# A change to a kernel

A Trainium2 kernel in raw Bass. Each change is traced through the code before it is run; then its result is given, and at the end why.

## The inputs

The reference program's inputs, by name, type and shape:

~~~text
x: float32 [12500, 256]
src: int32 [200000]
dst: int32 [200000]
edge_weight: float32 [200000]
L0_gnn_W: float32 [256, 256]
L0_gnn_b: float32 [256]
L0_gnn_W1: float32 [256, 256]
L0_gnn_b1: float32 [256]
L0_gnn_W2: float32 [256, 256]
L0_gnn_b2: float32 [256]
L0_mix_w_qkv: float32 [256, 768]
L0_mix_b_qkv: float32 [768]
L0_mix_kln_g: float32 [32]
L0_mix_kln_b: float32 [32]
L0_mix_vln_g: float32 [32]
L0_mix_vln_b: float32 [32]
L0_mix_w1: float32 [256, 256]
L0_mix_b1: float32 [256]
L0_mix_w2: float32 [256, 256]
L0_mix_b2: float32 [256]
L0_ffn_gamma: float32 [256]
L0_ffn_beta: float32 [256]
L0_ffn_Wr: float32 [256, 8]
L0_ffn_br: float32 [8]
L0_ffn_W1: float32 [8, 256, 512]
L0_ffn_b1: float32 [8, 512]
L0_ffn_W2: float32 [8, 512, 256]
L0_ffn_b2: float32 [8, 256]
~~~

## The kernel

This version passes the check below. Parts that the changes do not touch are left out, as marked.

~~~python
from contextlib import ExitStack
import concourse.bass as bass
from concourse import mybir
P = 128
N_NODES, D, N_EDGES = 12500, 256, 200000
HEADS, HEADC = 8, 32
N_EXPERTS, HIDDEN = 8, 512
EPS = 1e-5
DC = D // P
HC = HIDDEN // P
BLOCKS = -(-N_NODES // P)
assert BLOCKS % 2 == 0
# ... lines 13 to 16 left out
STEP_TILES = 16
STEPS = 104
TILES = STEPS * STEP_TILES
TILES_USED = N_EDGES // P + BLOCKS
assert TILES >= TILES_USED
# ... lines 22 to 25 left out
GRANULE = 1 << GRANULE_BITS
LOT = 28
LOTS = EDGE_COLS // LOT
CNT_ROWS = LOT + 2
EARLY_CHUNK, EARLY_CHUNKS = 4, 3
GROUPS_OUT = -(-(LOT * P + BLOCKS * 2 * (GRANULE - 1)) // (GRANULE * P))
# ... lines 32 to 40 left out
assert PIECES * SLOTS_OUT <= 512 and RANK_BANKS <= 6 and TILES * P < GRANULE * NOWHERE // 2 and LOTS <= P // 2
# ... lines 42 to 82 left out
def gps_layer(nc, A, out):
    with ExitStack() as whole:
# ... lines 85 to 87 left out
        def sem(name):
            k.sems.append(nc.alloc_semaphore(name=name))
            return k.sems[-1]
# ... lines 91 to 94 left out
        k.sem, k.phase_done = sem, phase_done
        k.sb = lambda name, shape, dt=F32, ctx=whole: ctx.enter_context(nc.sbuf_tensor(name, shape, dt))
        k.ps = lambda name, shape, ctx: ctx.enter_context(nc.psum_tensor(name, shape, F32))
        k.records, k.granules = [], []
        for r in range(2):
            records = nc.dram_tensor(f"records{r}", [P * TILES // GRANULE, 2 * GRANULE], F32).ap()
            k.granules.append(records)
            k.records.append(records.rearrange("g (r w) -> (g r) w", w=2))
# ... lines 103 to 135 left out
        with ExitStack() as sums:
            k.vsum = k.sb("vsum", [P, DC], F32, sums)
            kv_consts = ExitStack()
            k.acc = k.sb("acc", [P, BLOCKS, D], F32, sums)
            k.logits = k.acc[:, 0:LOGIT_BLOCKS, :].rearrange("p t d -> p (t d)")[:, 0:BLOCKS * N_EXPERTS].rearrange(
# ... lines 141 to 152 left out
            k.places = k.sb("places", [1, TILES], I32, kv_consts)
# ... lines 154 to 157 left out
            k.recs = k.sb("recs", [P, TILES + STEP_TILES, 2], I32, kv_consts)
# ... lines 159 to 168 left out
def sort_phases(k, ctx):
    s = Shared()
    room = k.acc[:, :, :].rearrange("p t d -> p (t d)")
# ... lines 172 to 180 left out
    s.before = lent(LOT * P // 2, BF16).rearrange("p (c e) -> p c e", e=P)
# ... lines 182 to 198 left out
def setup(k, s):
    nc, A = k.nc, k.A
    with ExitStack() as ctx:
# ... lines 202 to 206 left out
        zero = lent(TILES)
# ... lines 208 to 289 left out
        with nc.Block() as block:
            @block.sync
            def _(sp):
# ... lines 293 to 299 left out
                for r in range(2):
                    for half in range(2):
                        sp.dma_start(k.records[r].rearrange("(p t) w -> p (t w)", p=P)[:, half * TILES:(half + 1) * TILES],
# ... lines 303 to 319 left out
            def _(act):
                with nc.allow_non_contiguous_dma(reason="columns of a few hundred words"):
# ... lines 322 to 328 left out
                    for j, v in enumerate((A["vln_g"], A["vln_b"])):
# ... lines 330 to 343 left out
                for w, to in enumerate((gcn_WT, k.wqT)):
# ... lines 345 to 574 left out
                pe.wait_ge(rank_step, 5)
                pe.matmul(ps_cnt[1][:, 64:66], smaller[:, :], tiles_v[:, :], start=True, stop=True).then_inc(starts_done, 1)
                pe.wait_ge(wT_copied, 1)
                for c in range(DC):
                    for j in range(DC):
                        last = pe.matmul(psO[:, c * D:(c + 1) * D], gcn_WT[:, j, c * P:(c + 1) * P], gcn_W1[:, j, :],
                                         start=(j == 0), stop=(j == DC - 1))
                last.then_inc(folded, 1)
                pe.wait_ge(offs, 26)
                pe.matmul(ps_cnt[2][:, 0:LOTS], differ[:, :], shift[:, :], start=True, stop=True).then_inc(diff_done, 1)
                for j in range(2):
                    last = pe.transpose(ps_cnt[3][0:LOTS, j * P:(j + 1) * P], place_part[:, j, :], k.ident[:, :])
                last.then_inc(turned_done, 1)
                pe.matmul(psC[:, 0:P], k.ones[:, :], diag[:, :], start=True, stop=True).then_inc(start_row, 1)
                pe.wait_ge(rank_step, 6)
                pe.matmul(ps_cnt[0][:, 0:P], k.ones[:, :], perm_diag[:, :], start=True, stop=True).then_inc(perm_spread, 1)
                pe.wait_ge(offs, 33)
                for f in range(DC):
                    for j in range(DC):
                        last = pe.matmul(psC[:, 256 + f:257 + f], gcn_W1[:, j, f * P:(f + 1) * P], gcn_b[:, j:j + 1],
                                         start=(j == 0), stop=(j == DC - 1))
                last.then_inc(folded, 1)
                pe.wait_ge(wq_ready, DC)
                for j in range(DC):
                    for c in range(DC):
                        last = pe.transpose(psW[:, j, c * P:(c + 1) * P], wq[:, c, j * P:(j + 1) * P], k.ident[:, :])
                last.then_inc(wT_ready, 1)
N_SMALL_DMAS = 3 + 1 + 2 + 2 + 2 * HEADS_PER_CHUNK + DC * HEADS_PER_CHUNK
def sort_edges(k, s):
    nc, A = k.nc, k.A
    s.taken = s.scratch_from
    ctx = ExitStack()
    with ctx:
        sb = lambda name, shape, dt=F32: k.sb(name, shape, dt, ctx)
        in_lane = s.lent(LOT * P, BF16).rearrange("p (u c l) -> p u c l", u=2, l=P)
        valued = s.lent(PIECES * LOT * SLOTS_OUT, BF16).rearrange("p (u q v c s) -> p u q v c s", u=2, q=SIDES, v=PIECES,
                                                                  s=SLOTS_OUT)
        passed = sb("sort_passed", [P, 2, GROUPS_OUT * P], BF16)
        in_slot = sb("sort_in_slot", [P, LOT, SLOTS_OUT], BF16)
        piece2 = sb("sort_piece2", [P, 2, SIDES, PIECES, SIDE, 2], BF16)
        q = sb("sort_q", [P, LOT])
        others = sb("sort_others", [P, 2, BLOCKS])
        own = sb("sort_own", [P, 1])
        q_i = sb("sort_q_i", [P, LOT], I32)
        lane_i = sb("sort_lane_i", [P, LOT], I32)
        high_i = sb("sort_high_i", [P, LOT], I32)
        low_i = sb("sort_low_i", [P, LOT], I32)
        slot_i = sb("sort_slot_i", [P, LOT], I32)
        lane2 = sb("sort_lane2", [P, LOT, 2], BF16)
        slot2 = sb("sort_slot2", [P, LOT, 2], BF16)
        rec = sb("sort_rec", [P, 2, SLOTS_OUT, 2])
        moved = sb("sort_moved", [P, GROUPS_OUT])
        addr = sb("sort_addr", [P, 2, GROUPS_OUT], I32)
        ps_rank = [k.ps(f"ps_rank{g}", [P, 512], ctx) for g in range(RANK_BANKS)]
        ps_out = k.ps("ps_out", [P, 512], ctx)
        ps_addr = k.ps("ps_addr", [P, 512], ctx)
        OUT = ps_out[:, 0:PIECES * SLOTS_OUT].rearrange("p (v s) -> p v s", v=PIECES)
        MOVED = ps_addr[:, 0:3 * GROUPS_OUT].rearrange("p (g j) -> p g j", j=3)
        scattered = [k.sem(f"scattered{h}") for h in range(2)]
        (same_done, ranked, reduced, q_done, split_done, slot_done, lane2_done, slot2_done, lane_done, eq_done,
         valued_done, piece2_done, passed_done, moved_done, shifted, addr_done, out_done, rec_done, held, own_made, picked,
         act_ranked) = (
            k.sem("sort_" + name) for name in ("same_done ranked reduced q_done split_done slot_done lane2_done slot2_done lane_done "
            "eq_done valued_done piece2_done passed_done moved_done shifted addr_done out_done rec_done held own_made picked "
            "act_ranked").split())
        BY_DVE = RANK_BANKS - BANKS_BY_ACT
        COLS_BY_ACT = RANK_COLS * BANKS_BY_ACT
        REDUCED_CREDIT, PICK_CREDIT, ONE, TWO, VALUED_CREDIT = BY_DVE, COLS_BY_ACT, 1, 2, 2 * SIDES
        SCATTERS = 16 * GROUPS_OUT
        cols = lambda g: range(g * RANK_COLS, min((g + 1) * RANK_COLS, LOT))
        pairs = lambda a: a.rearrange("p (n two) -> p n two", two=2)
        def lots(eng, body):
            for h in range(2):
                body(h, h, 0, 2)
            with eng.Fori(1, LOTS // 2 - 1) as i:
                for h in range(2):
                    body(2 * i + h, h, i, 2)
# ... lines 652 to 658 stand in the diff
                for c in range(EARLY_CHUNKS):
                    for u, at in enumerate(k.naturals(sp, EARLY_CHUNK * c, EARLY_CHUNK)):
# ... lines 661 to 666 stand in the diff
                    pool.wait_ge(rec_done, n + 1 + ONE)
                    pool.wait_ge(addr_done, n + 1)
                    pool.sem_inc(held, 1)
                    for g in range(GROUPS_OUT):
                        pool.indirect_dma_start(
                            out=k.granules[h], out_offset=bass.IndirectOffsetOnAxis(addr[:, h, g:g + 1], 0),
                            in_=rec[:, h, g * GRANULE:(g + 1) * GRANULE, :].rearrange("p s w -> p (s w)"), in_offset=None,
                            bounds_check=P * TILES // GRANULE - 1, oob_is_err=False,
                            compute_op=ALU.add).then_inc(scattered[h], 16)
                lots(pool, body)
                for h in range(2):
                    pool.wait_ge(scattered[h], SCATTERS * (LOTS // 2))
            @block.scalar
            def _(act):
                act.wait_ge(own_made, 1)
                def picks(n, h):
                    act.wait_ge(q_done, n + ONE)
                    for g in range(BANKS_BY_ACT):
                        act.wait_ge(act_ranked, BANKS_BY_ACT * n + g + 1)
                        for m in cols(g):
                            at = (m - cols(g).start) * BLOCKS
                            act.wait_ge(picked, COLS_BY_ACT * n + m - 1 + PICK_CREDIT)
                            last = act.activation(others[:, (m + h) % 2, :], ps_rank[g][:, at:at + BLOCKS], ACT.Relu, bias=own[:, :],
                                                  accum_out=q[:, m:m + 1])
                            last.then_inc(picked, 1)
                picks(0, 0)
                def body(n, h, i, left):
                    act.wait_ge(valued_done, SIDES * (n - 1) + VALUED_CREDIT)
                    for side in range(SIDES):
                        act.activation(piece2[:, h, side, :, :, :],
                                       s.pieces[:, :, bass.ds(n * LOT + side * SIDE, SIDE)].unsqueeze(3).to_broadcast(
                                           [P, PIECES, SIDE, 2]), ACT.Copy).then_inc(piece2_done, 1)
                    act.wait_ge(moved_done, n - 1 + TWO)
                    act.activation(passed[:, h, :], s.granule, ACT.Sign, bias=s.not_yet[:, bass.ds(n, 1)]).then_inc(passed_done, 1)
                    if left > 0:
                        picks(n + 1, 1 - h)
                lots(act, body)
            @block.vector
            def _(dve):
                dve.memset(own[:, :], -SAME).then_inc(own_made, 1)
                dve.sem_inc(reduced, REDUCED_CREDIT)
                dve.sem_inc(picked, PICK_CREDIT)
                dve.sem_inc(q_done, ONE)
                dve.sem_inc(valued_done, VALUED_CREDIT)
                dve.sem_inc(rec_done, ONE)
                dve.sem_inc(shifted, ONE)
                def positions(n):
                    for g in range(BANKS_BY_ACT, RANK_BANKS):
                        c = cols(g)
                        dve.wait_ge(ranked, BY_DVE * n + g - BANKS_BY_ACT + 1)
                        dve.tensor_reduce(q[:, c.start:c.stop],
                                          ps_rank[g][:, 0:BLOCKS * len(c)].rearrange("p (c b) -> p c b", b=BLOCKS),
                                          AX.X, ALU.max).then_inc(reduced, 1)
                    dve.wait_ge(reduced, BY_DVE * n + BY_DVE + REDUCED_CREDIT)
                    dve.wait_ge(picked, COLS_BY_ACT * n + COLS_BY_ACT + PICK_CREDIT)
                    dve.tensor_copy(q_i[:, :], q[:, :]).then_inc(q_done, 1)
                    dve.wait_ge(q_done, n + 1 + ONE)
                    dve.tensor_scalar(lane_i[:, :], q_i[:, :], GRANULE_BITS, P - 1, ALU.arith_shift_right,
                                      ALU.bitwise_and).then_inc(split_done, 1)
                    dve.tensor_scalar(high_i[:, :], q_i[:, :], 7, GROUP_MASK, ALU.arith_shift_right,
                                      ALU.bitwise_and).then_inc(split_done, 1)
                    dve.tensor_scalar(low_i[:, :], q_i[:, :], GRANULE - 1, None, ALU.bitwise_and).then_inc(split_done, 1)
                    dve.wait_ge(split_done, 3 * n + 3)
                    dve.tensor_tensor(slot_i[:, :], high_i[:, :], low_i[:, :], ALU.bitwise_or).then_inc(slot_done, 1)
                    dve.tensor_copy(lane2[:, :, :], lane_i[:, :].unsqueeze(2).to_broadcast([P, LOT, 2])).then_inc(lane2_done, 1)
                    dve.wait_ge(slot_done, n + 1)
                    dve.tensor_copy(slot2[:, :, :], slot_i[:, :].unsqueeze(2).to_broadcast([P, LOT, 2])).then_inc(slot2_done, 1)
                def routes(n, h):
                    dve.wait_ge(lane2_done, n + 1)
                    dve.tensor_tensor(in_lane[:, h, :, :].rearrange("p c (l two) -> p c l two", two=2),
                                      pairs(s.iota_b).unsqueeze(1).to_broadcast([P, LOT, P // 2, 2]),
                                      lane2[:, :, :].unsqueeze(2).to_broadcast([P, LOT, P // 2, 2]),
                                      ALU.is_equal).then_inc(lane_done, 1)
                    dve.wait_ge(slot2_done, n + 1)
                    dve.tensor_tensor(in_slot[:, :, :].rearrange("p c (s two) -> p c s two", two=2),
                                      pairs(s.iota_b[:, 0:SLOTS_OUT]).unsqueeze(1).to_broadcast([P, LOT, SLOTS_OUT // 2, 2]),
                                      slot2[:, :, :].unsqueeze(2).to_broadcast([P, LOT, SLOTS_OUT // 2, 2]),
# ... lines 744 to 753 left out
                def leave(n, h, i):
                    dve.wait_ge(moved_done, n + 1 + TWO)
                    dve.tensor_reduce(moved[:, :], MOVED, AX.X, ALU.add).then_inc(shifted, 1)
                    start_after(dve, scattered[h], SCATTERS * i)
                    dve.wait_ge(shifted, n + 1 + ONE)
                    dve.tensor_tensor(addr[:, h, :], moved[:, :], s.granule_col, ALU.add).then_inc(addr_done, 1)
                    dve.wait_ge(out_done, n + 1)
# ... lines 761 to 774 left out
            def _(pe):
# ... lines 776 to 798 left out
                def compact(n, h):
                    pe.wait_ge(lane_done, n + 1)
                    pe.wait_ge(rec_done, n + ONE)
                    for c in range(LOT):
                        side, at = c // SIDE, c % SIDE
                        if at == 0:
                            pe.wait_ge(valued_done, SIDES * n + side + 1 + VALUED_CREDIT)
                        last = pe.matmul(OUT, in_lane[:, h, c, :], valued[:, h, side, :, at, :], start=(c == 0),
                                         stop=(c == LOT - 1))
                    last.then_inc(out_done, 1)
                for h in range(2):
                    ranks(h, h)
                def body(n, h, i, left):
                    moves(n, h)
                    compact(n, h)
                    if left > 1:
                        ranks(n + 2, h)
                lots(pe, body)
def degrees_rows_table(k):
    nc, A = k.nc, k.A
    TRIPS = TILES // P
    GROUP = P // 2
    GROUPS_T = 2 * TRIPS
    NORM = EARLY_CHUNK
    NORMS = -(-BLOCKS // NORM)
    LEAD = 3
    ACT_STORES = 8
    HEAD = 2
    X_AHEAD = 9
    OUT_RING = 3
    LATE, LATE_AFTER = 22, 17
    FIRST_GROUPS = 13
    FIRST = FIRST_GROUPS * GROUP
    HIGH, LOW = P // 32, 32
    EW_PIECES = 3
    WIDE = EW_PIECES * HIGH
    HALF_BANK = GROUP // 2
    READY = [BLOCKS * P * j // TILES_USED for j in range(TRIPS)] + [BLOCKS]
    assert TRIPS * P == TILES and HALF_BANK * WIDE <= 512 and HEAD + 1 == LEAD and LEAD + 3 < NORMS <= GROUPS_T + LEAD
    assert all(READY[j + 1] <= NORM * (2 * j + 2 + LEAD) for j in range(TRIPS))
    with ExitStack() as ctx:
        sb = lambda name, shape, dt=F32: k.sb(name, shape, dt, ctx)
        lent = k.acc[:, BLOCKS - 2 * TRIPS:, :].rearrange("p (r g) w -> p r g w", r=2)
        by_tile = [lent[:, r, :, :] for r in range(2)]
        rest = by_tile[0].rearrange("p g w -> p (g w)")[:, 0:TILES]
        rest2 = by_tile[0].rearrange("p g w -> p (g w)")[:, TILES:2 * TILES]
        numbers_from, bias_from = BLOCKS - 3 * TRIPS, BLOCKS - 3 * TRIPS - 4
        numbers = k.acc[:, numbers_from:numbers_from + TRIPS, :].rearrange("p g w -> p (g w)").bitcast(I32)
        high_i, low_i = numbers[:, 0:TILES], numbers[:, TILES:2 * TILES]
        bias_room = k.acc[0:1, bias_from:numbers_from, :].rearrange("p g w -> p (g w)")
        pieces = bias_room[:, 0:2 * D].bitcast(BF16)[:, 0:BIAS_PIECES * D].rearrange("p (v d) -> p v d", d=D)
        bias_rest = bias_room[:, 2 * D:4 * D].rearrange("p (v d) -> p v d", d=D)
        EW = EW_PIECES * 2
        first_ew3 = by_tile[1].rearrange("p g w -> p (g w)")[:, TRIPS * D - FIRST * EW // 2:].bitcast(BF16).rearrange(
            "p (t v two) -> p t v two", v=EW_PIECES, two=2)
        assert NORM * LEAD <= bias_from and 2 * TILES == TRIPS * D and FIRST * EW // 2 <= TRIPS * D and BIAS_PIECES == 3
        assert FIRST * EW // 2 <= (BLOCKS - NORM * LATE) * D and FIRST < TILES
        high2 = sb("rows_high2", [P, TILES, 2], BF16)
        low2 = sb("rows_low2", [P, TILES, 2], BF16)
        last_ew3 = sb("rows_ew3", [P, TILES - FIRST, EW_PIECES, 2], BF16)
        iota_b = sb("rows_iota_b16", [P, LOW], BF16)
        tile_col_i = sb("rows_tile_col_i", [P, TRIPS], I32)
        tile_col = sb("rows_tile_col", [P, TRIPS])
        begun = sb("rows_begun", [P, BLOCKS + 1])
        of_block = sb("rows_of_block", [P, 2, BLOCKS])
        at_high = sb("rows_at_high", [P, GROUP, HIGH], BF16)
        at_low = sb("rows_at_low", [P, 2, GROUP, LOW], BF16)
        weighted = sb("rows_weighted", [P, 2, GROUP, EW_PIECES, HIGH], BF16)
        kept = sb("rows_kept", [LOW, 2, HIGH, P])
        tile_degT = sb("rows_tile_degT", [P, P])
        deg = sb("rows_deg", [P, BLOCKS])
        guarded = sb("rows_guarded", [P, BLOCKS])
        skip = sb("rows_skip", [P, 2, NORM, D])
        stats = sb("rows_stats", [P, 2, NORM, 6])
        mv = sb("rows_mv", [P, BLOCKS, 2])
        std = sb("rows_std", [P, BLOCKS])
        rstd = sb("rows_rstd", [P, BLOCKS])
        shift = sb("rows_shift", [P, BLOCKS])
        up1 = sb("rows_up1", [P, BLOCKS])
        ps_T = [k.ps(f"ps_rows_T{r}", [P, 512], ctx) for r in range(2)]
# ... lines 879 to 885 stand in the diff
        table_out, bias_put, bias_cut = k.sem("rows_table_out"), k.sem("rows_bias_put"), k.sem("rows_bias_cut")
        (iota_made, const_done, joined, turned, unturned, loc_done, two_done, piece_done, rest_done, deg_begun,
         high_done, low_done, weighted_done, tile_summed, tile_kept, gathered, gathered_kept, block_summed, deg_added,
         guarded_done, root_done, inverse_done, dinv_done, act_scaled, dve_scaled, stats_done, mv_done, std_done, rstd_done,
         shift_done, xn_done, skip_done, up_done, begun_done, of_block_done, spread_done) = (
            k.sem("rows_" + name) for name in ("iota_made const_done joined turned unturned loc_done two_done piece_done rest_done "
            "deg_begun high_done low_done weighted_done tile_summed tile_kept gathered gathered_kept block_summed deg_added "
            "guarded_done root_done inverse_done dinv_done act_scaled dve_scaled stats_done mv_done std_done rstd_done "
            "shift_done xn_done skip_done up_done begun_done of_block_done spread_done").split())
        x_blocks = A["x"].rearrange("(t p) d -> p t d", p=P)
        xn_blocks = k.xn_dram.rearrange("(t p) d -> p t d", p=P)
        skip_blocks = k.skip_dram.rearrange("(p t) d -> p t d", p=P)
        table_blocks = k.table.rearrange("(t p) d -> p t d", p=P)
        turns = [(w, g) for g in range(0, TRIPS, 4) for w in range(2)]
        span = lambda g: range(g, min(g + 4, TRIPS))
        blocks_of = lambda c: range(NORM * c, min(NORM * c + NORM, BLOCKS))
        loads_of = lambda c: 16 * sum(len(blocks_of(b)) for b in range(c % X_AHEAD, c + 1, X_AHEAD) if b >= EARLY_CHUNKS)
        x = lambda n: k.x_early[:, n, :] if n < NORM * EARLY_CHUNKS else k.acc[:, n, :]
        parts = [(slice(0, FIRST), first_ew3), (slice(FIRST, TILES), last_ew3)]
        pairs = lambda a: a.rearrange("p (n two) -> p n two", two=2)
        ready = lambda j: range(READY[j], READY[j + 1])
        act_share = lambda j: range(READY[j], READY[j] + (len(ready(j)) if j + 1 < TRIPS else len(ready(j)) // 2))
        dve_share = lambda j: range(act_share(j).stop, READY[j + 1])
        act_total = lambda j: sum(len(act_share(i)) for i in range(j + 1))
        dve_total = lambda j: sum(len(dve_share(i)) for i in range(j + 1))
        def stored(eng, j):
            for r in range(OUT_RING):
                chunks = [c for c in range(r, NORMS, OUT_RING) if blocks_of(c).start < READY[j + 1]]
                if chunks:
                    eng.wait_ge(xn_out[r], 16 * len(chunks))
# ... lines 916 to 926 stand in the diff
                        sp.wait_ge(bias_put, 16)
                    if b.stop > numbers_from:
                        sp.wait_ge(spread_done, 2)
                    if b.stop > BLOCKS - 2 * TRIPS:
                        sp.wait_ge(piece_done, 6)
                    if c >= LATE:
                        sp.wait_ge(weighted_done, FIRST_GROUPS)
                    for n, at in zip(b, k.naturals(sp, b.start, len(b))):
                        sp.dma_start(k.acc[:, n:n + 1, :], x_blocks[:, bass.ds(at, 1), :]).then_inc(x_in[c % X_AHEAD], 16)
                def put(c):
                    b = blocks_of(c)
                    start_after(sp, xn_out[c % OUT_RING], 16 * (c // OUT_RING))
                    sp.wait_ge(skip_done, b.stop)
                    sp.dma_start(skip_blocks[:, b.start:b.stop, :], skip[:, c % 2, 0:len(b), :]).then_inc(skip_out[c % 2], 16)
                    sp.wait_ge(xn_done, b.stop)
                    sp.dma_start(xn_blocks[:, b.start:b.stop, :], k.acc[:, b.start:b.stop, :]).then_inc(xn_out[c % OUT_RING], 16)
                def put_table(j):
                    by_sp = ready(j) if j < ACT_STORES else dve_share(j)
                    if not by_sp:
                        return
                    at = k.naturals(sp, by_sp.start, len(by_sp))
                    sp.wait_ge(act_scaled, act_total(j))
                    sp.wait_ge(dve_scaled, dve_total(j))
                    for u, n in enumerate(by_sp):
                        sp.dma_start(table_blocks[:, bass.ds(at[u], 1), :], k.acc[:, n:n + 1, :]).then_inc(table_out, 16)
                for c in range(EARLY_CHUNKS, EARLY_CHUNKS + 2):
                    load(c)
                sp.wait_ge(bias_cut, 2 * BIAS_PIECES)
                sp.dma_start(k.bias3[:, :], pieces[0:1, :, :]).then_inc(bias_put, 16)
                for c in range(EARLY_CHUNKS + 2, X_AHEAD):
                    load(c)
                tabled = 0
                for c in range(NORMS):
                    put(c)
                    if c >= LEAD + 7 and (c - LEAD) % 2 == 1:
                        put_table(tabled)
                        tabled += 1
                    if c + X_AHEAD < LATE:
                        load(c + X_AHEAD)
                    if c == LATE_AFTER:
                        for later in range(LATE, NORMS):
                            load(later)
                for j in range(tabled, TRIPS):
                    put_table(j)
                for r in range(2):
                    sp.wait_ge(skip_out[r], 16 * len(range(r, NORMS, 2)))
                sp.wait_ge(table_out, 16 * BLOCKS)
            @block.gpsimd
            def _(pool):
                pool.iota(tile_col_i[:, :], pattern=[[P, TRIPS]], base=0, channel_multiplier=1).then_inc(iota_made, 1)
                def blocks_of_tiles(j):
                    pool.wait_ge(const_done, 2)
                    start_after(pool, of_block_done, j)
                    pool.tensor_scalar(begun[:, :], k.tile_row[:, :], tile_col[:, j:j + 1], None, ALU.is_le).then_inc(begun_done, 1)
                    pool.wait_ge(begun_done, j + 1)
                    start_after(pool, block_summed, j - 1)
                    pool.tensor_tensor(of_block[:, j % 2, :], begun[:, 0:BLOCKS], begun[:, 1:], ALU.subtract).then_inc(of_block_done, 1)
                def skipped(c):
                    pool.wait_ge(shift_done, c + 1)
                    pool.wait_ge(up_done, c + 1)
                    start_after(pool, skip_out[c % 2], 16 * (c // 2))
                    for u, n in enumerate(blocks_of(c)):
                        pool.tensor_scalar(skip[:, c % 2, u, :], x(n), up1[:, n:n + 1], shift[:, n:n + 1], ALU.mult,
                                           ALU.add).then_inc(skip_done, 1)
                def spread():
                    pool.wait_ge(unturned, len(turns))
                    pool.wait_ge(two_done, 2)
                    pool.wait_ge(const_done, 2)
                    pool.tensor_scalar(high_i, k.recs[:, 0:TILES, 1], 0.0, tile_col[:, 0:1], ALU.is_equal, ALU.mult).then_inc(spread_done, 1)
                for c in range(LEAD):
                    skipped(c)
                spread()
                for c in range(LEAD, NORMS + 6):
                    if (c - LEAD) % 2 == 0 and (c - LEAD) // 2 < TRIPS:
                        blocks_of_tiles((c - LEAD) // 2)
                    if c < NORMS:
                        skipped(c)
            @block.scalar
            def _(act):
# ... lines 1006 to 1009 left out
                def normalised(c):
# ... lines 1011 to 1014 left out
                    for n in b:
                        act.activation(k.acc[:, n, :], x(n), ACT.Identity, scale=rstd[:, n:n + 1],
                                       bias=shift[:, n:n + 1]).then_inc(xn_done, 1)
                ew = k.recs[:, 0:TILES, 1].bitcast(F32)
                def piece(v, of):
                    for part, ew3 in parts:
                        act.activation(ew3[:, :, v, :], of[:, part].unsqueeze(2).to_broadcast([P, part.stop - part.start, 2]),
# ... lines 1022 to 1026 left out
                for n, (w, g) in enumerate(turns):
                    act.wait_ge(turned, n + 1)
                    to = k.recs[:, g * P:span(g).stop * P, w]
                    act.activation(to if w == 0 else to.bitcast(F32), ps_T[n % 2][:, 0:P * len(span(g))],
                                   ACT.Identity).then_inc(unturned, 1)
                act.wait_ge(unturned, len(turns))
                piece(0, ew)
                normalised(HEAD)
                act.wait_ge(rest_done, 2)
                piece(1, rest)
                deviations(LEAD)
                act.wait_ge(rest_done, 4)
                piece(2, rest2)
                deviations(LEAD + 1)
                def keep_sums(j):
                    act.wait_ge(gathered, j + 1)
                    start_after(act, block_summed, j)
                    act.activation(tile_degT[:, :], ps_d[:, 0:P], ACT.Identity).then_inc(gathered_kept, 1)
                def roots(j):
                    cut = slice(READY[j], READY[j + 1])
                    act.wait_ge(guarded_done, j + 1)
                    act.activation(guarded[:, cut], guarded[:, cut], ACT.Sqrt).then_inc(root_done, 1)
                def scaled(j):
                    act.wait_ge(dinv_done, j + 1)
                    stored(act, j)
                    for n in act_share(j):
                        act.activation(k.acc[:, n, :], k.acc[:, n, :], ACT.Copy, scale=k.dinv[:, n:n + 1]).then_inc(act_scaled, 1)
                    if j >= ACT_STORES:
                        at = k.naturals(act, READY[j], len(act_share(j)))
                        act.wait_ge(act_scaled, act_total(j))
                        for u, n in enumerate(act_share(j)):
                            act.dma_start(table_blocks[:, bass.ds(at[u], 1), :], k.acc[:, n:n + 1, :]).then_inc(table_out, 16)
                for g in range(GROUPS_T + 6):
                    c = g + LEAD
                    if c + 2 < NORMS:
                        deviations(c + 2)
                    if g >= 3 and g % 2 == 1 and (g - 3) // 2 < TRIPS:
                        keep_sums((g - 3) // 2)
                    if g >= 5 and g % 2 == 1 and (g - 5) // 2 < TRIPS:
                        roots((g - 5) // 2)
                    if g >= 6 and g % 2 == 0 and (g - 6) // 2 < TRIPS:
                        scaled((g - 6) // 2)
                    if c < NORMS:
                        normalised(c)
            @block.vector
            def _(dve):
                def moments(c):
                    if c >= EARLY_CHUNKS:
                        dve.wait_ge(x_in[c % X_AHEAD], loads_of(c))
                    for u, n in enumerate(blocks_of(c)):
                        dve.bn_stats(stats[:, c % 2, u, :], x(n)).then_inc(stats_done, 1)
                    for u, n in enumerate(blocks_of(c)):
                        dve.wait_ge(stats_done, n + 1)
                        dve.bn_aggr(mv[:, n, :], stats[:, c % 2, u, :]).then_inc(mv_done, 1)
                def inverses(c):
                    at = slice(blocks_of(c).start, blocks_of(c).stop)
                    dve.wait_ge(std_done, c + 1)
                    dve.reciprocal(rstd[:, at], std[:, at]).then_inc(rstd_done, 1)
                    dve.wait_ge(rstd_done, c + 1)
                    dve.tensor_scalar(up1[:, at], rstd[:, at], 1.0, None, ALU.add).then_inc(up_done, 1)
                    dve.scalar_tensor_tensor(out=shift[:, at], in0=mv[:, at, 0], scalar=-1.0, in1=rstd[:, at],
                                             op0=ALU.mult, op1=ALU.mult).then_inc(shift_done, 1)
                def cut_bias():
                    left = k.bias_sum[0:1, :]
                    dve.memset(k.ones3[:, :], 1.0).then_inc(bias_cut, 1)
                    for v in range(BIAS_PIECES):
                        dve.tensor_copy(pieces[:, v, :], left).then_inc(bias_cut, 1)
                        if v + 1 < BIAS_PIECES:
                            dve.wait_ge(bias_cut, 2 * v + 2)
                            dve.tensor_tensor(bias_rest[:, v, :], left, pieces[:, v, :], ALU.subtract).then_inc(bias_cut, 1)
                            dve.wait_ge(bias_cut, 2 * v + 3)
                            left = bias_rest[:, v, :]
                dve.memset(k.recs[:, TILES:, :], 0).then_inc(deg_begun, 1)
                dve.memset(deg[:, :], 1.0).then_inc(deg_begun, 1)
                dve.tensor_copy(iota_b[:, :], k.iota_row[:, 0:LOW]).then_inc(const_done, 1)
                dve.wait_ge(iota_made, 1)
                dve.tensor_copy(tile_col[:, :], tile_col_i[:, :]).then_inc(const_done, 1)
                moments(0)
                moments(1)
                inverses(0)
                cut_bias()
                inverses(1)
                moments(HEAD)
# ... lines 1110 to 1116 stand in the diff
                    part = slice(g * P, span(g).stop * P)
                    if w == 0:
                        dve.wait_ge(unturned, n + 1)
                        dve.tensor_scalar(high_i[:, part], k.recs[:, part, 0], DST_BITS + 5, None,
                                          ALU.logical_shift_right).then_inc(loc_done, 1)
                        dve.tensor_scalar(low_i[:, part], k.recs[:, part, 0], DST_BITS, LOW - 1, ALU.logical_shift_right,
                                          ALU.bitwise_and).then_inc(loc_done, 1)
                dve.wait_ge(loc_done, len(turns))
                dve.tensor_copy(high2[:, :, :], high_i[:, :].unsqueeze(2).to_broadcast([P, TILES, 2])).then_inc(two_done, 1)
                dve.tensor_copy(low2[:, :, :], low_i[:, :].unsqueeze(2).to_broadcast([P, TILES, 2])).then_inc(two_done, 1)
                ew = k.recs[:, 0:TILES, 1].bitcast(F32)
                def rests(v, of, to):
                    for m, (part, ew3) in enumerate(parts):
                        dve.wait_ge(piece_done, 2 * v + m + 1)
                        dve.tensor_tensor(to[:, part], of[:, part], ew3[:, :, v, 0], ALU.subtract).then_inc(rest_done, 1)
                rests(0, ew, rest)
                moments(LEAD)
                rests(1, rest, rest2)
                moments(LEAD + 1)
                inverses(LEAD)
                dve.wait_ge(two_done, 2)
                dve.wait_ge(piece_done, 6)
                def one_hots(g):
                    r = g % 2
                    part = slice(g * GROUP, (g + 1) * GROUP)
                    ew3 = first_ew3[:, part, :, :] if g < FIRST_GROUPS else last_ew3[:, part.start - FIRST:part.stop - FIRST, :, :]
                    start_after(dve, weighted_done, g)
                    dve.tensor_tensor(
                        at_high[:, :, :].rearrange("p t (a two) -> p t a two", two=2),
                        pairs(iota_b[:, 0:HIGH]).unsqueeze(1).to_broadcast([P, GROUP, HIGH // 2, 2]),
                        high2[:, part, :].unsqueeze(2).to_broadcast([P, GROUP, HIGH // 2, 2]), ALU.is_equal).then_inc(high_done, 1)
                    start_after(dve, tile_summed, g - 1)
                    dve.tensor_tensor(
                        at_low[:, r, :, :].rearrange("p t (c two) -> p t c two", two=2),
                        pairs(iota_b).unsqueeze(1).to_broadcast([P, GROUP, LOW // 2, 2]),
                        low2[:, part, :].unsqueeze(2).to_broadcast([P, GROUP, LOW // 2, 2]), ALU.is_equal).then_inc(low_done, 1)
                    dve.wait_ge(high_done, g + 1)
                    dve.tensor_tensor(
                        weighted[:, r, :, :, :].rearrange("p t v (a two) -> p t v a two", two=2),
                        at_high[:, :, :].rearrange("p t (a two) -> p t a two", two=2).unsqueeze(2).to_broadcast(
                            [P, GROUP, EW_PIECES, HIGH // 2, 2]),
                        ew3.unsqueeze(3).to_broadcast([P, GROUP, EW_PIECES, HIGH // 2, 2]),
                        ALU.mult).then_inc(weighted_done, 1)
                def keep(g):
                    j = g // 2
                    dve.wait_ge(tile_summed, g + 1)
                    start_after(dve, gathered, j - 1)
                    for q in range(2):
                        at = g % 2 * GROUP + q * HALF_BANK
                        dve.tensor_reduce(kept[:, j % 2, :, at:at + HALF_BANK],
                                          ps_t[g % 2][q][0:LOW, 0:HALF_BANK * WIDE].rearrange(
                                              "c (t v a) -> c a t v", v=EW_PIECES, a=HIGH), AX.X, ALU.add).then_inc(tile_kept, 1)
                def degrees(j):
                    cut = slice(READY[j], READY[j + 1])
                    dve.wait_ge(block_summed, j + 1)
                    dve.wait_ge(deg_begun, 2)
                    start_after(dve, deg_added, j)
                    start_after(dve, dinv_done, j)
                    dve.tensor_tensor(deg[:, :], deg[:, :], DEG[j % 2], ALU.add).then_inc(deg_added, 1)
                    dve.wait_ge(deg_added, j + 1)
                    dve.tensor_scalar(guarded[:, cut], deg[:, cut], 2.0 ** -100, None, ALU.max).then_inc(guarded_done, 1)
                def inverse_roots(j):
                    cut = slice(READY[j], READY[j + 1])
                    dve.wait_ge(root_done, j + 1)
                    dve.reciprocal(guarded[:, cut], guarded[:, cut]).then_inc(inverse_done, 1)
                    dve.wait_ge(inverse_done, j + 1)
                    dve.scalar_tensor_tensor(out=k.dinv[:, cut], in0=deg[:, cut], scalar=0.0, in1=guarded[:, cut],
                                             op0=ALU.is_gt, op1=ALU.mult).then_inc(dinv_done, 1)
                def scaled(j):
                    dve.wait_ge(dinv_done, j + 1)
                    stored(dve, j)
                    for n in dve_share(j):
                        dve.tensor_scalar(k.acc[:, n, :], k.acc[:, n, :], k.dinv[:, n:n + 1], None, ALU.mult).then_inc(dve_scaled, 1)
                for g in range(GROUPS_T + 6):
                    c = g + LEAD
                    if c + 2 < NORMS:
                        moments(c + 2)
                    if g < GROUPS_T:
                        one_hots(g)
                    if g == 1:
                        dve.wait_ge(spread_done, 1)
                        dve.tensor_tensor(k.recs[:, 0:TILES, 0], k.recs[:, 0:TILES, 0], high_i, ALU.max).then_inc(spread_done, 1)
# ... lines 1199 to 1202 left out
                    if g >= 4 and g % 2 == 0 and (g - 4) // 2 < TRIPS:
                        degrees((g - 4) // 2)
                    if g >= 5 and g % 2 == 1 and (g - 5) // 2 < TRIPS:
                        inverse_roots((g - 5) // 2)
                    if g >= 6 and g % 2 == 0 and (g - 6) // 2 < TRIPS:
                        scaled((g - 6) // 2)
            @block.tensor
            def _(pe):
                for n, (w, g) in enumerate(turns):
                    pe.wait_ge(joined, g // 4 + 1)
                    start_after(pe, unturned, n - 1)
                    for j in span(g):
                        last = pe.transpose(ps_T[n % 2][:, (j - g) * P:(j - g + 1) * P],
                                            by_tile[0][:, j, :].rearrange("p (l w) -> p w l", w=2)[:, w, :], k.ident[:, :])
# ... lines 1217 to 1261 left out
def gather_and_mix(k):
# ... lines 1263 to 1273 left out
    with ExitStack() as ctx:
# ... lines 1275 to 1352 left out
        acc_row = k.acc[:, :, :].rearrange("p t d -> p (t d)")
# ... lines 1354 to 1379 left out
        with nc.Block() as block:
            @block.sync
            def _(sp):
# ... lines 1383 to 1404 left out
                def put_x1(i):
                    sp.dma_start(by_node(k.x1_rows)[:, bass.ds(2 * i, 2), :], k.acc[:, bass.ds(2 * i, 2), :]).then_inc(x1_out, 16)
# ... lines 1407 to 1429 left out
            def _(pool):
                pool.memset(headmask[:, :], 0.0).then_inc(mask_made, 1)
                pool.wait_ge(mask_made, 1)
                for h in range(HEADS_PER_CHUNK):
                    part_of = slice(h * HEADC, (h + 1) * HEADC)
# ... lines 1435 to 1452 left out
            def _(act):
# ... lines 1454 to 1468 left out
                def aggregated(n, i):
# ... lines 1470 to 1472 left out
                    for h in both:
                        act.activation(h7[:, h:h + 1, :], k.acc[:, bass.ds(2 * i + h, 1), :], ACT.Copy,
# ... lines 1475 to 1533 left out
            def _(dve):
# ... lines 1535 to 1610 left out
                def skipped(i, u, uses):
# ... lines 1612 to 1614 left out
                    dve.tensor_tensor(k.acc[:, bass.ds(2 * i, 2), :], ps_o, skip[:, u, :, :], ALU.add).then_inc(x1_done, 1)
                def moments(i):
                    dve.wait_ge(x1_done, i + 1)
                    dve.sem_inc(head_held, 1)
                    for h in both:
                        dve.bn_stats(stats[:, h, :], k.acc[:, bass.ds(2 * i + h, 1), :][:, 0, :]).then_inc(stats_done, 1)
# ... lines 1621 to 1628 left out
                def normalised(i):
# ... lines 1630 to 1633 left out
                    for h in both:
                        dve.tensor_scalar(xl[:, h:h + 1, :], k.acc[:, bass.ds(2 * i + h, 1), :], mv[:, h, 0:1],
# ... lines 1636 to 1696 left out
            def _(pe):
                acc = dict(start=False, stop=False, skip_group_check=True)
# ... lines 1699 to 1714 left out
                def summed(m, u):
                    pe.wait_ge(k_scaled, m + 1)
                    for c in range(DC):
                        pe.matmul(vk_wide[:, c, :], kv[:, u, DC + c, 0:P], kv[:, u, c, :], **acc)
                    pe.matmul(KSUM, k.ones[:, :], kv[:, u, 0:DC, 0:P], **acc).then_inc(k_summed, 1)
# ... lines 1720 to 1843 left out
def route(k):
    nc = k.nc
    with ExitStack() as ctx:
# ... lines 1847 to 1855 left out
        free = k.acc[:, LOGIT_BLOCKS:PARTS[0], :].rearrange("p t d -> p (t d)")
# ... lines 1857 to 1927 left out
        with nc.Block() as block:
# ... lines 1929 to 1971 left out
            def _(dve):
# ... lines 1973 to 2041 left out
                for n, (f, at) in enumerate(CHUNKS_P):
# ... lines 2043 to 2080 left out
            def _(pe):
# ... lines 2082 to 2097 left out
                for n, (f, at) in enumerate(CHUNKS_P):
# ... lines 2099 to 2109 left out
def experts(k):
    nc, A = k.nc, k.A
    with ExitStack() as ctx:
# ... lines 2113 to 2129 left out
        back = k.acc[:, 0:behind, :].rearrange("p (h r b) d -> p h r b d", h=2, r=BACK_ROWS)
        TAILS = (PARTS[0] - behind) // (TOP * TAIL)
        tails = k.acc[:, behind:behind + TAILS * TOP * TAIL, :].rearrange("p (h r b) d -> p h r b d", h=TAILS, r=TOP)
# ... lines 2133 to 2179 left out
        with nc.Block() as block:
            @block.sync
            def _(sp):
                def load(c, h):
                    cut = bass.ds(c * BACK, BACK)
                    for r, rows in enumerate((x1_v, *y_v)):
# ... lines 2186 to 2237 left out
            def _(act):
# ... lines 2239 to 2255 left out
                for c in range(TAIL_CHUNKS):
                    act.wait_ge(tail_added, TOP * TAIL * (c + 1))
                    for n in range(PARTS[0] + c * TAIL, PARTS[0] + (c + 1) * TAIL):
                        act.dma_start(out_v[:, bass.ds(k.natural(act, n), 1), :], k.acc[:, n:n + 1, :]).then_inc(tail_out, 16)
                act.wait_ge(tail_out, 16 * TAIL * TAIL_CHUNKS)
            @block.vector
            def _(dve):
# ... lines 2263 to 2308 left out
                for c in range(TAIL_CHUNKS):
                    dve.wait_ge(tail_in[c], 16 * TOP)
                    for j in range(TOP):
                        for b in range(TAIL):
# ... lines 2313 to 2315 left out
                            here = k.acc[:, n:n + 1, :]
# ... lines 2317 to 2383 left out
~~~

## The check

Each version is built for the chip and then run in the instruction-level simulator with its race detector on. The run must end, and the outputs must be finite and agree with the reference within bounds. A version can fail by a data race, a semaphore race, a deadlock, NaN or inf, wrong values, a read of memory that it has not written, or a refusal by the build. The simulator fills memory that was never written with NaN and refuses most reads of bytes that still belong to an earlier tile.

## Change 1, to the kernel above

~~~diff
--- before.py
+++ after.py
@@ -652,7 +652,8 @@
             for h in range(2):
                 body(LOTS - 2 + h, h, LOTS // 2 - 1, 1 - h)
         x_blocks = A["x"].rearrange("(t p) d -> p t d", p=P)
-        early_in = k.sem("early_in")
+        early_in, recs_in = k.sem("early_in"), k.sem("sort_recs_in")
+        by_tile = k.acc[:, BLOCKS - 2 * (TILES // P):, :].rearrange("p (r g) w -> p r g w", r=2)
         with nc.Block() as block:
             @block.sync
             def _(sp):
@@ -661,6 +662,12 @@
                         n = EARLY_CHUNK * c + u
                         sp.dma_start(k.x_early[:, n:n + 1, :], x_blocks[:, bass.ds(at, 1), :]).then_inc(early_in, 16)
                 sp.wait_ge(early_in, 16 * EARLY_CHUNK * EARLY_CHUNKS)
+                sp.wait_ge(out_done, LOTS)
+                for r in range(2):
+                    sp.wait_ge(scattered[r], SCATTERS * (LOTS // 2))
+                for r in range(2):
+                    sp.dma_start(by_tile[:, r, :, :], k.records[r].rearrange("(g p l) w -> p g (l w)", p=P, l=P)).then_inc(recs_in, 16)
+                sp.wait_ge(recs_in, 32)
             @block.gpsimd
             def _(pool):
                 def body(n, h, i, left):
@@ -879,7 +886,6 @@
         ps_t = [[k.ps(f"ps_rows_tile{r}{q}", [P, 512], ctx) for q in range(2)] for r in range(2)]
         ps_d = k.ps("ps_rows_degT", [P, 512], ctx)
         DEG = [ps_T[r][:, 0:BLOCKS] for r in range(2)]
-        recs_in = [k.sem(f"rows_recs_in{g}") for g in range(len(range(0, TRIPS, 4)))]
         x_in = [k.sem(f"rows_x_in{r}") for r in range(X_AHEAD)]
         xn_out = [k.sem(f"rows_xn_out{r}") for r in range(OUT_RING)]
         skip_out = [k.sem(f"rows_skip_out{r}") for r in range(2)]
@@ -916,11 +922,6 @@
         with nc.Block() as block:
             @block.sync
             def _(sp):
-                for n, g in enumerate(range(0, TRIPS, 4)):
-                    part = slice(g, span(g).stop)
-                    for r in range(2):
-                        sp.dma_start(by_tile[r][:, part, :],
-                                     k.records[r].rearrange("(g p l) w -> p g (l w)", p=P, l=P)[:, part, :]).then_inc(recs_in[n], 16)
                 def load(c):
                     b = blocks_of(c)
                     if b.stop > bias_from >= b.start:
@@ -1110,7 +1111,6 @@
                 inverses(HEAD)
                 for n, g in enumerate(range(0, TRIPS, 4)):
                     part = slice(g, span(g).stop)
-                    dve.wait_ge(recs_in[n], 32)
                     dve.tensor_tensor(by_tile[0][:, part, :], by_tile[0][:, part, :], by_tile[1][:, part, :],
                                       ALU.add).then_inc(joined, 1)
                 for n, (w, g) in enumerate(turns):
~~~

### Trace

1. The diff, in order.
- Hunk 1, `sort_edges`: adds semaphore `recs_in` (named `sort_recs_in`) and the view `by_tile` over the tail of `k.acc`.
- Hunk 2, the sync program of `sort_edges`: adds a wait on `out_done`, two on `scattered[r]`, two loads from `k.records[r]` into `by_tile`, and a wait on `recs_in`.
- Hunk 3, `degrees_rows_table`: drops the list `recs_in`.
- Hunk 4: drops the chunked loads from its sync program.
- Hunk 5: drops `dve.wait_ge(recs_in[n], 32)` before the `joined` adds.

2. Numbers. `BLOCKS = -(-12500 // 128)` = 98. `TILES = 104 * 16` = 1664, so `TILES // P` = 13. `by_tile` starts at block 98 - 26 = 72 and covers blocks 72 to 97: r=0 is 72..84 and r=1 is 85..97. In `degrees_rows_table`, `lent = k.acc[:, BLOCKS - 2 * TRIPS:, :]` with TRIPS = 13 and the same rearrange gives the same bytes. The rows are written and read through views of `k.acc`, at identical addresses.

3. Shapes. A records tensor is [128*1664/GRANULE, 2*GRANULE], viewed as 212992 rows of 2 words. `"(g p l) w -> p g (l w)"` with p = l = 128 gives g = 13 and a last dim of 256, so [128, 13, 256]. The destination `by_tile[:, r, :, :]` is [128, 13, 256]. The removed code used the same view cut at 0, 4, 8 and 12, so parts of 4, 4, 4 and 1, whose union is g = 0..12. Source and destination are both F32, so there is no cast; the Trainium skill requires GpSimd for cast or accumulate. The partition comes from dim 0. Runs are 1024 bytes, 128*13 = 1664 of them over 16 engines, so 104 each, far under the 65,535 that the skill's DMA page allows for a sync-issued DMA.

4. Are all record rows final in DRAM when the loads are issued? Every scatter carries `.then_inc(scattered[h], 16)`, with GROUPS_OUT of them per lot, and each h takes LOTS//2 lots: `lots` issues one lot per h before the loop, LOTS//2 - 2 in `Fori(1, LOTS // 2 - 1)`, and one after. The total is 16*GROUPS_OUT*(LOTS//2) = `SCATTERS * (LOTS // 2)`, exactly the value the sync engine waits for. Several scatters may be in flight on one semaphore, and the skill warns that a partial count does not say which bytes landed. Here the wait is for the complete total, so no later increment can stand in for a missing one. Both r values are waited for before either load. Closed.

5. The zeroing of the records is issued in `setup`. Its wait is in left-out lines, but the accumulating scatters already need the zeros in place, and the new loads come after all scatters, so no new dependence arises.

6. Do the loads overwrite memory still in use? `room` in `sort_phases` is all of `k.acc`, and `in_lane`, `valued`, `s.pieces`, `s.granule`, `s.iota_b` and others are lent from it. Whether each reaches block 72 is in left-out lines; the worst case, that they all do, is tested.
- `in_lane` and `valued`: read by `compact`, whose last matmul increments `out_done`, once per lot. The sync engine waits for LOTS. The skill states that matmuls complete in program order, so the earlier 27 of that lot and everything before them are finished.
- `s.pieces`: read by the `piece2` activations, with `piece2_done`. The consumer that forms `valued` is in part left out, but `valued` is needed by `compact` through `valued_done`, so it precedes `out_done`.
- `s.iota_b`: read by the `lane_done` compare, which PE awaits, and by the `in_slot` compare that feeds `valued`. Covered in the same way.
- `s.granule` and `s.not_yet`: read by the `passed` activation, with `passed_done`. The moves consume `passed`, and `leave` waits `moved_done`. `addr_done` follows, the pool waits `addr_done` at n + 1, then scatters, and the sync engine waits for the scatters.
- `s.granule_col`: read by the add that itself increments `addr_done`. Covered.

7. Is there work after the last lot that no wait covers? The last two calls pass `left` = 1 and 0. ACT runs `picks(n + 1, ...)` only for left > 0, so none after lot LOTS-1. PE runs `ranks(n + 2, h)` only for left > 1, so the last rank is lot LOTS-1. Those ranks read operands that may be lent, and they feed `positions` through `ranked` and `act_ranked`, then `lane2_done`, `lane_done` and `compact`. In addition, `ranks(LOTS-1)` is issued on PE ahead of that lot's `compact`. The DVE body itself is left out; from the printed pieces its outputs for the last lot all feed `rec` or `addr`, and the pool waits `rec_done` n + 1 + ONE before scattering. Nothing printed touches the room later.

8. Can the waits lock up? The sync engine first issues the early x loads, waits `early_in` 16*4*3 = 192, and only then waits on the other engines. No printed instruction in this block waits on something the sync engine produces later, since `early_in` and `recs_in` are local to it. `out_done` reaches LOTS with no credit: the DVE `sem_inc` calls list `reduced`, `picked`, `q_done`, `valued_done`, `rec_done` and `shifted`, not `out_done`. DVE likewise waits `out_done` at n + 1, which agrees.

9. Semaphore count on the new one: two DMAs of 16 each, a wait of 32, one waiter. The wait is the full sum, so neither DMA can be missing. The list being removed held 4 semaphores, and one is added, in a different phase. Pool and sync both wait on `scattered`, which changes no value.

10. `early_in` destination: do the new loads hit `k.x_early`? In `degrees_rows_table` `moments(0)` and `moments(1)` read `x(n)` from `k.x_early` for n < 12, while the old loads into blocks 72..97 could already be running with no wait between them. Both sets of bytes had to live together, so they are disjoint.

11. The degree phase without `recs_in`. The `joined` adds read both halves of `by_tile`. Those bytes landed before the sync engine's program in the `sort_edges` block ended, by `sp.wait_ge(recs_in, 32)`, and the new block's instructions come after that block. Do any writes fall on blocks 72..97 before `joined`? `load(c)` with `b.stop > BLOCKS - 2 * TRIPS` waits `piece_done` 6. `numbers` spans blocks 59..71 and the bias room 55..58, both below 72. `first_ew3` lies in r=1 and is written by `piece`, after `act.wait_ge(unturned, len(turns))`, which follows PE's wait on every `joined`. `rest` in r=0 is written after `piece_done`. All safe.

12. The sync loads in this phase now begin with `load(3)`, `load(4)`: blocks 12..19 of `k.acc`, untouched by `cut_bias` and `by_tile`. They may start earlier than before, but the previous block is over. The removed DVE wait guarded only the record loads, and `recs_in` has no other printed user. `for n, g in enumerate(...)` leaves n unused, which is harmless.

13. Left-out code between `sort_edges` and `degrees_rows_table` could in principle write the room, but nothing printed does.

14. Weighing. The riskiest new access is the write of `k.acc` blocks 72..97 while lent sort buffers may overlap them. It is closed by `sp.wait_ge(out_done, LOTS)` with the two full `scattered` waits. The DRAM read is closed by the same scatter totals, and the later reads by the `recs_in` wait of 32. No fault is met; the forecast is a pass, with the remaining doubt in the left-out DVE body and the lent layout.

Verdict before the run: it passes the check (chance of passing: 90 in 100).

### Result

The version passed the check.

## Why change 1 passed

A near version failed with a data race:

~~~text
RaceCondition: Single-core race (core 0)
WRITE(acc) without proper synchronization with prior op READ(acc) which is PE instruction #5373, but this WRITE is only synchronized with PE instructions through #5367. The current op is SDMA packets on HWDGE queue of SP (qSPDynamicHW) engines 0,1,2,3,4,5,6,7,8,9,10,11,12,13,14,15 (#30 on engine 0).
Prior Instruction I-2109 :  PE Matmult wait:S[sort_valued_done]>=115 out=[dt.float32@ps_out_set:[[512, 128], [1, 240]]] in=[dt.bfloat16@acc_set+42874:[[50176, 128], [560, 6], [1, 40]], dt.bfloat16@acc_set+32570:[[50176, 128], [1, 128]]] start_tensor_calc=True stop_tensor_calc=False tile_size=(128, 128) tile_position=(0, 0) 
[cut]
~~~

From that version to this one:

~~~diff
--- before.py
+++ after.py
@@ -663,6 +663,8 @@
                         sp.dma_start(k.x_early[:, n:n + 1, :], x_blocks[:, bass.ds(at, 1), :]).then_inc(early_in, 16)
                 sp.wait_ge(early_in, 16 * EARLY_CHUNK * EARLY_CHUNKS)
+                sp.wait_ge(out_done, LOTS)
                 for r in range(2):
                     sp.wait_ge(scattered[r], SCATTERS * (LOTS // 2))
+                for r in range(2):
                     sp.dma_start(by_tile[:, r, :, :], k.records[r].rearrange("(g p l) w -> p g (l w)", p=P, l=P)).then_inc(recs_in, 16)
                 sp.wait_ge(recs_in, 32)
~~~

The easiest break is the overwrite of sort buffers lent from `k.acc`. `by_tile` begins at block 72, that is bf16 element 72 * 512 = 36864 of the 50176 in each partition, and half r=0 ends at 43520. The message places one matmul operand at `acc_set+42874`, with pattern 6 by 40 and step 560: this is `valued`, and it starts inside r=0. The other operand, at 32570, lies below the view.

The near version waited only for `scattered[0]` before it issued the r=0 load. That covers the even lots. The matmul named, which waits for `sort_valued_done` >= 115 and has `start_tensor_calc=True`, is the first of a `compact`, likely that of the last, odd lot. Nothing ordered the load after it.

Here `sp.wait_ge(out_done, LOTS)` waits for the last matmul of every lot, and PE matmuls complete in program order by the Trainium skill. Both `scattered` waits also stand before either load. The scatters of the last lot wait for `rec_done`, so the second wait likely orders the load on its own; neither half alone was run. The same full totals make the DRAM records final, and `sp.wait_ge(recs_in, 32)` covers the later adds. The deciding rule comes from the code and the message: a load into lent room must follow its last reader.

The trace in hindsight. The forecast was right. Step 6 decided it: it took the worst case for the lent buffers and closed `valued` with `out_done` at LOTS. Steps 4 and 9 closed the DRAM read and the landing of the rows with full totals. 

Step 6 did not know which lent buffers reach block 72; the message now shows that `valued` does. Steps 5, 7 and 13 rested partly on left-out lines: the zeroing wait in `setup`, the DVE body, and the code between the phases. The pass settles those doubts for the simulator's run, not for the chip.

To carry over. When a load is moved earlier into memory lent to a running phase, check that its wait covers the last reader of every lent buffer over all lots. A full wait on one of two alternating semaphores counts only its own half of the lots, and, when the last lot is in the other half, leaves that lot uncovered.
